# A change to a kernel

A Trainium2 kernel in raw Bass. Each change is traced through the code before it is run; then its result is given, and at the end why.

## The inputs

The reference program's inputs, by name, type and shape:

~~~text
x: float32 [2, 2048, 512]
ctx_1024: float32 [2, 128, 512]
mask_BxSxS2_ik1: int32 [2, 2048, 128]
L0_xattn_Wq: float32 [512, 1024]
L0_xattn_bq: float32 [1024]
L0_xattn_Wk: float32 [512, 1024]
L0_xattn_bk: float32 [1024]
L0_xattn_Wv: float32 [512, 1024]
L0_xattn_bv: float32 [1024]
L0_xattn_Wo: float32 [1024, 512]
L0_xattn_bo: float32 [512]
L0_xattn_gamma: float32 [512]
L0_xattn_beta: float32 [512]
L1_xattn_Wq: float32 [512, 512]
L1_xattn_Wk: float32 [512, 512]
L1_xattn_Wv: float32 [512, 512]
L1_xattn_Wo: float32 [512, 512]
L1_xattn_bo: float32 [512]
L1_xattn_ln_gamma: float32 [512]
L1_xattn_ln_beta: float32 [512]
~~~

## The kernel

This version passes the check below. Parts that the changes do not touch are left out, as marked.

~~~python
import math
from contextlib import ExitStack
import numpy as np
import concourse.bass as bass
from concourse import mybir
P = 128
B, S, D, KEYS = 2, 2048, 512, 128
H0, DK0 = 16, 64
H1, DK1 = 16, 32
E0, E1 = H0 * DK0, H1 * DK1
QB = 512
NB = B * S // QB
NBB = NB // B
QT = QB // P
KC = D // P
C0, C1 = E0 // P, E1 // P
HC0, HC1 = P // DK0, P // DK1
G = 4
HG = H0 // G
LN_EPS = 1e-5
SUM_EPS = 1e-15
SCALE1 = 1.0 / math.sqrt(DK1)
HEADROOM = 40.0
TW = C0 * P
def cross_attention_program(nc, x_t, x_n, mask_t, ctx_t, wq0, wk0, wv0, wo0, wq1, wk1, wv1, wo1,
# ... lines 26 to 28 left out
    ALU, ACT, AX = mybir.AluOpType, mybir.ActivationFunctionType, mybir.AxisListType
    u_dram = nc.dram_tensor("u_dram", [NB, QT, P, TW], f32, kind="Internal").ap()
    sums_dram = nc.dram_tensor("sums_dram", [NB, H0, QB], f32, kind="Internal").ap()
    r_dram = nc.dram_tensor("r_dram", [NB, QT, H0, P], f32, kind="Internal").ap()
    xb_dram = nc.dram_tensor("xb_dram", [NB, QT, P, D], f32, kind="Internal").ap()
    with ExitStack() as ctx:
        def sb(stack, name, shape, dt=f32):
            return stack.enter_context(nc.sbuf_tensor(name, shape, dt))
        def sem(name):
            return ctx.enter_context(nc.semaphore(name))
        regions, t = [], {}
        def region(kib, *layouts):
            for layout in layouts:
                with ExitStack() as stack:
                    layout(stack)
            sb(ctx, f"region{len(regions)}", [P, kib * 256])
            regions.append(kib)
        def put(stack, names, shape, dt=f32):
            for name in names.split():
                t[name] = sb(stack, name, shape, dt)
        def skip(stack, kib):
            sb(stack, f"skip{len(regions)}_{len(t)}_{kib}", [P, kib * 256])
        def named(names):
            return (t[name] for name in names.split())
# ... lines 53 to 86 left out
        region(8, lambda k: put(k, "x_raw", [P, KC, QB]), lambda k: put(k, "z0", [P, QT, D]))
        region(32, lambda k: (put(k, "wk1_sb wv1_sb", [P, KC, E1]), put(k, "xn", [P, QT, D]),
                              put(k, "mask_raw", [P, QB], i32), put(k, "mask_f", [P, QB]),
                              put(k, "sums_out", [P, QB]), put(k, "den", [P, NB // 2, P])),
               lambda k: put(k, "bv_sb", [P, E0]),
               lambda k: (put(k, "wq1_hi wq1_lo", [P, KC, E1], f32r), put(k, "wo1_hi wo1_lo", [P, C1, D], f32r)))
        region(4, lambda k: put(k, "ctx_sb", [P, KC, B * KEYS]), lambda k: put(k, "den1", [P, QB]))
        region(2, lambda k: put(k, "bo0_b", [P, D]), lambda k: put(k, "be1_b", [P, D]))
        k1_hi, k1_lo, v1, ctx_sb, summer, hs1, ident = named("k1_hi k1_lo v1 ctx_sb summer hs1 ident")
        g0_b, bb1_b, g1_b, be1_b, g0_col, b0_col, bq_sb, bk_sb, bq1_sb = named(
            "g0_b bb1_b g1_b be1_b g0_col b0_col bq_sb bk_sb bq1_sb")
        maxes, mx1, sh1, m_all, tile_mx, top, neg_mx, eps, m_eps, low_rows, top1 = named(
            "maxes mx1 sh1 m_all tile_mx top neg_mx eps m_eps low_rows top1")
        st0, st1, mv0, mv1, vs0, vs1, rs0, rs1, nu0, nu1, nm0, nm1, mhalf = named(
            "st0 st1 mv0 mv1 vs0 vs1 rs0 rs1 nu0 nu1 nm0 nm1 mhalf")
        wq0_hi, wq0_lo, wo0_hi, wo0_lo, scores, wk0_sb, wv0_sb = named(
            "wq0_hi wq0_lo wo0_hi wo0_lo scores wk0_sb wv0_sb")
        a1_hi, a1_lo, a1_raw, r1_hi, r1_split, s_stage = named("a1_hi a1_lo a1_raw r1_hi r1_split s_stage")
        q0_hi, q0_lo, yt_hi, yt_lo, q1_hi, q1_lo, r_first = named(
            "q0_hi q0_lo yt_hi yt_lo q1_hi q1_lo r_first")
        k0_hi, k0_lo, x_hi, x_lo, a_lo, a_hi, a_raw, wo_stage = named(
            "k0_hi k0_lo x_hi x_lo a_lo a_hi a_raw wo_stage")
        v0, u_out, w_stage, resid, z1, r_bc, x_raw, z0 = named("v0 u_out w_stage resid z1 r_bc x_raw z0")
        wk1_sb, wv1_sb, xn, mask_raw, mask_f, sums_out, den, bv_sb = named(
            "wk1_sb wv1_sb xn mask_raw mask_f sums_out den bv_sb")
        wq1_hi, wq1_lo, wo1_hi, wo1_lo, bo0_b, den1 = named("wq1_hi wq1_lo wo1_hi wo1_lo bo0_b den1")
        beta0_b, sel1_raw = w_stage[:, 0:D], w_stage[:, D:D + C1 * P]
        bank = [ctx.enter_context(nc.psum_tensor(f"bank{n}", [P, 512], f32)) for n in range(8)]
        A_BANKS, L0_BANKS = [bank[1], bank[0]], [bank[0], *bank[2:5]]
        U_BANKS, SUM_BANK = bank[5:7], bank[7]
        MAX_BANK, K1_BANKS = bank[2], [bank[1], bank[0], *bank[3:5]]
        Z_BANKS, TQ_BANKS, L_BANKS = bank[0:2], bank[2:4], bank[4:8]
        SUM1_BANK = TQ_BANKS[1]
        MAX1_BANKS = [Z_BANKS[0], Z_BANKS[1], Z_BANKS[1], L_BANKS[0]]
        def max1_bank(i, c):
            return Z_BANKS[0] if i == NB - 1 and c == C1 - 1 else MAX1_BANKS[c]
        LAST_BANKS = [[*TQ_BANKS, *Z_BANKS], [*TQ_BANKS, *L_BANKS[0:2]]]
        def sems(names):
            return (sem(name) for name in names.split())
        k0_loaded = [sem(f"k0_loaded{n}") for n in range(4)]
        v0_loaded, wq0_loaded, kv1_loaded, small_loaded, consts_loaded = sems(
            "v0_loaded wq0_loaded kv1_loaded small_loaded consts_loaded")
        x_loaded, mask_loaded, xn_loaded, xb_stored, u_stored, sums_stored = sems(
            "x_loaded mask_loaded xn_loaded xb_stored u_stored sums_stored")
        wo0_loaded, w1_loaded, den_loaded, r_stored = sems("wo0_loaded w1_loaded den_loaded r_stored")
        first_loaded = [sem(f"first_loaded{n}") for n in range(QT)]
        u_loaded = [sem(f"u_loaded{n}") for n in range(QT)]
        xb_loaded = [sem(f"xb_loaded{n}") for n in range(QT)]
        r_loaded = [sem(f"r_loaded{n}") for n in range(2)]
        sel_loaded, be1_loaded, out_stored = sems("sel_loaded be1_loaded out_stored")
        kv_psum_ready, k_hi_ready, kv_done, wq0_hi_ready, wq0_ready = sems(
            "kv_psum_ready k_hi_ready kv_done wq0_hi_ready wq0_ready")
        kv1_psum_ready, k1_hi_ready, kv1_done = sems("kv1_psum_ready k1_hi_ready kv1_done")
        x_hi_ready, x_ready, mask_ready, xb_ready = sems("x_hi_ready x_ready mask_ready xb_ready")
        q_psum_ready, q_hi_ready, q_ready, logits_ready, masked_ready = sems(
            "q_psum_ready q_hi_ready q_ready logits_ready masked_ready")
        tile_max_ready, max_row_ready, top_ready, all_max_ready, run_max_ready, shift_ready = sems(
            "tile_max_ready max_row_ready top_ready all_max_ready run_max_ready shift_ready")
        exp_ready, probs_ready, u_psum_ready, sums_psum_ready, u_saved = sems(
            "exp_ready probs_ready u_psum_ready sums_psum_ready u_saved")
        m_eps_ready, mhalf_ready, eps_ready, den_ready, rec_ready = sems(
            "m_eps_ready mhalf_ready eps_ready den_ready rec_ready")
        wo0_hi_ready, wo0_ready, w1_hi_ready, w1_ready, bb1_ready, hs_ready, bq1_psum_ready, bq1_ready = sems(
            "wo0_hi_ready wo0_ready w1_hi_ready w1_ready bb1_ready hs_ready bq1_psum_ready bq1_ready")
        attn0_ready, a0_hi_ready, a0_ready, o0_ready = sems("attn0_ready a0_hi_ready a0_ready o0_ready")
        z0_ready, bn0_ready, mv0_ready, var0_ready, nu0_ready, rstd0_ready, nm0_ready, n0_ready = sems(
            "z0_ready bn0_ready mv0_ready var0_ready nu0_ready rstd0_ready nm0_ready n0_ready")
        rg_ready, resid_ready = sems("rg_ready resid_ready")
        yt_psum_ready, yt_hi_ready, yt_ready, q1_psum_ready, q1_hi_ready, q1_ready = sems(
            "yt_psum_ready yt_hi_ready yt_ready q1_psum_ready q1_hi_ready q1_ready")
        logits1_ready, scores1_ready, max_row1_ready, top1_ready, amax1_ready, shift1_ready, probs1_ready = sems(
            "logits1_ready scores1_ready max_row1_ready top1_ready amax1_ready shift1_ready probs1_ready")
        sums1_psum_ready, den1_ready, rec1_ready, r1_hi_ready, r1_ready, bc1_ready, u1_psum_ready, u1_saved = sems(
            "sums1_psum_ready den1_ready rec1_ready r1_hi_ready r1_ready bc1_ready u1_psum_ready u1_saved")
        attn1_ready, a1_hi_ready, a1_ready, o1_ready = sems("attn1_ready a1_hi_ready a1_ready o1_ready")
        z1_ready, bn1_ready, mv1_ready, var1_ready, nu1_ready, rstd1_ready, nm1_ready, n1_ready = sems(
            "z1_ready bn1_ready mv1_ready var1_ready nu1_ready rstd1_ready nm1_ready n1_ready")
        ng1_ready, out_ready, last_ready = sems("ng1_ready out_ready last_ready")
        first_scaled = sem("first_scaled")
        block = ctx.enter_context(nc.Block())
        def heads(c):
            return range(HC1 * c, HC1 * (c + 1))
        def qcols(n):
            return slice(n * P, (n + 1) * P)
        def f(ap):
            return ap.bitcast(f32)
        @block.sync
        def _(sp):
            def chunks(w):
                return w.rearrange("(c p) n -> p c n", p=P)
            def load_x(i):
                if i > 0:
                    sp.wait_ge(x_ready, i)
                sp.dma_start(x_raw[:], x_t[i].rearrange("(c p) n -> p c n", p=P)).then_inc(x_loaded, 16)
            def load_mask(i):
                if i > 0:
                    sp.wait_ge(mask_ready, i)
                sp.dma_start(mask_raw[:], mask_t[i]).then_inc(mask_loaded, 16)
            def load_xn(i):
                if i > 0:
                    sp.wait_ge(xb_stored, 16 * i)
                sp.dma_start(xn[:], x_n[i].rearrange("(t p) n -> p t n", p=P)).then_inc(xn_loaded, 16)
            def store_xb(i):
                sp.wait_ge(xb_ready, i + 1)
                sp.dma_start(xb_dram[i].rearrange("t p n -> p t n"), xn[:]).then_inc(xb_stored, 16)
            def store_u(i):
                sp.wait_ge(u_saved, (C0 + 1) * i + C0)
                sp.dma_start(u_dram[i].rearrange("t p n -> p t n"),
                             u_out[:].rearrange("p t c q -> p t (c q)")).then_inc(u_stored, 16)
            def store_sums(i):
                sp.wait_ge(u_saved, (C0 + 1) * (i + 1))
                for g in range(G):
                    first = C0 * (g % 2) + g // 2
                    sp.dma_start(sums_dram[i, first:first + 2 * HG - 1:2, :],
                                 sums_out[32 * g:32 * g + HG, :]).then_inc(sums_stored, 16)
            def load_den(i):
                sp.wait_ge(sums_stored, 16 * G * (i + 1))
                for n in range(QT):
                    first = 64 * (i % 2) + H0 * n
                    sp.dma_start(den[first:first + H0, i // 2, :],
                                 sums_dram[i, :, qcols(n)]).then_inc(den_loaded, 16)
            def store_r(i):
                half = slice(64 * (i % 2), 64 * (i % 2) + 64)
                sp.dma_start(r_dram[i].rearrange("t r q -> (t r) q"), den[half, i // 2, :]).then_inc(r_stored, 16)
            sp.dma_start(ctx_sb[:], chunks(ctx_t)).then_inc(k0_loaded[0], 16)
            for n in range(4):
                cols = slice(n * E0 // 4, (n + 1) * E0 // 4)
                sp.dma_start(wk0_sb[:, :, cols], chunks(wk0)[:, :, cols]).then_inc(k0_loaded[n], 16)
            for dst, src in ((bk_sb, bk0), (bq_sb, bq0), (summer, sum_sel), (low_rows, low_row)):
                sp.dma_start(dst[:], src).then_inc(small_loaded, 16)
            sp.dma_start(bv_sb[:], bv0.partition_broadcast(P)).then_inc(small_loaded, 16)
            sp.dma_start(w_stage[:].rearrange("p (c n) -> p c n", c=KC), chunks(wq0)).then_inc(wq0_loaded, 16)
            sp.dma_start(wv0_sb[:], chunks(wv0)).then_inc(v0_loaded, 16)
            load_x(0)
            load_mask(0)
            load_xn(0)
            for dst, src in ((bo0_b, bo0), (g0_b, gamma0), (bb1_b, bo1), (g1_b, gamma1)):
                sp.dma_start(dst[:], src.partition_broadcast(P)).then_inc(consts_loaded, 16)
            for dst, src in ((ident, identity), (g0_col, gcol0), (b0_col, bcol0)):
                sp.dma_start(dst[:], src).then_inc(consts_loaded, 16)
            sp.wait_ge(wq0_ready, 1)
            sp.dma_start(sel1_raw, head_sel).then_inc(sel_loaded, 16)
            sp.dma_start(beta0_b, beta0.partition_broadcast(P)).then_inc(consts_loaded, 16)
            load_x(1)
            store_xb(0)
            load_xn(1)
            load_mask(1)
            load_x(2)
            sp.wait_ge(kv_done, C0 + B * E0 // 512)
            for dst, src in ((wk1_sb, wk1), (wv1_sb, wv1)):
                sp.dma_start(dst[:], chunks(src)).then_inc(kv1_loaded, 16)
            for i in range(1, NB):
                if i + 2 < NB:
                    load_x(i + 2)
                if i + 1 < NB:
                    load_mask(i + 1)
                if i == NB - 1:
                    sp.wait_ge(q_psum_ready, C0 * NB)
                    sp.dma_start(wo_stage[:].rearrange("p (c n) -> p c n", c=C0), chunks(wo0)).then_inc(wo0_loaded, 16)
                store_u(i - 1)
                store_sums(i - 1)
                store_xb(i)
                if i + 1 < NB:
                    load_xn(i + 1)
                load_den(i - 1)
            def load_u(i, n):
                if i > 0:
                    sp.wait_ge(o0_ready, QT * (i - 1) + n + 1)
                sp.dma_start(a_raw[:, n, :], u_dram[i, n]).then_inc(u_loaded[n], 16)
            def load_r(i, n):
                slot = n % 2
                sp.wait_ge(attn0_ready, QT * i + n - 1)
                for half in range(2):
                    sp.dma_start(r_bc[half * DK0:(half + 1) * DK0, slot, :],
                                 r_dram[i, n, half * C0:(half + 1) * C0, :].rearrange("r q -> (r q)")
                                 .partition_broadcast(DK0)).then_inc(r_loaded[slot], 16)
            def load_xb(i, n):
                if i > 0:
                    sp.wait_ge(yt_psum_ready, QT * (i - 1) + n + 1)
                    sp.wait_ge(rg_ready, 2 * (i - 1) + n // 2 + 1)
                sp.dma_start(z0[:, n, :], xb_dram[i, n]).then_inc(xb_loaded[n], 16)
            def store_out(i):
                sp.wait_ge(out_ready, 2 * (i + 1))
                sp.dma_start(out[i].rearrange("(t p) n -> p t n", p=P), z1[:]).then_inc(out_stored, 16)
            sp.wait_ge(logits_ready, H0 * NB)
            sp.wait_ge(u_stored, 16 * (NB - 1))
            for n in range(QT):
                load_u(0, n)
            sp.wait_ge(rec_ready, 1)
            store_r(0)
            sp.wait_ge(r_stored, 16)
            for n in range(QT):
                for half in range(2):
                    sp.dma_start(r_first[half * DK0:(half + 1) * DK0, n, :],
                                 r_dram[0, n, half * C0:(half + 1) * C0, :].rearrange("r q -> (r q)")
                                 .partition_broadcast(DK0)).then_inc(first_loaded[n], 16)
            sp.wait_ge(x_ready, NB)
            sp.wait_ge(xb_stored, 16 * NB)
            for n in range(QT):
                load_xb(0, n)
            sp.dma_start(be1_b[:], beta1.partition_broadcast(P)).then_inc(be1_loaded, 16)
            sp.wait_ge(u_psum_ready, C0 * NB)
            sp.wait_ge(sums_psum_ready, NB)
            sp.dma_start(s_stage[:, 0:2048].rearrange("p (c n) -> p c n", c=KC), chunks(wq1)).then_inc(w1_loaded, 16)
            sp.dma_start(s_stage[:, 2048:4096].rearrange("p (c n) -> p c n", c=C1), chunks(wo1)).then_inc(w1_loaded, 16)
            store_sums(NB - 1)
            store_u(NB - 1)
            load_den(NB - 1)
            for i in range(1, NB):
                sp.wait_ge(rec_ready, i + 1)
                store_r(i)
            sp.wait_ge(u_stored, 16 * NB)
            sp.wait_ge(r_stored, 16 * NB)
            for i in range(NB + 1):
                more = i + 1 < NB
                if more:
                    for n in (0, 1):
                        load_u(i + 1, n)
                        load_r(i + 1, n)
                if i >= 2:
                    store_out(i - 2)
                if more:
                    for n in (2, 3):
                        load_u(i + 1, n)
                        load_r(i + 1, n)
                    for n in range(QT):
                        load_xb(i + 1, n)
            for n in (1, 0, 2, 3):
                sp.wait_ge(*((out_ready, 2 * (NB - 1) + 1) if n == 0 else (last_ready, n)))
                sp.dma_start(out[NB - 1].rearrange("(t p) n -> p t n", p=P)[:, n, :],
                             z1[:, n, :]).then_inc(out_stored, 16)
            sp.wait_ge(out_stored, 16 * (NB - 1 + QT))
        @block.tensor
        def _(pe):
            def key_product(dst, w, c):
                for k in range(KC):
                    last = nc.tensor.matmul(dst[:, 0:B * KEYS], w[:, k, c * P:(c + 1) * P], ctx_sb[:, k, :],
                                            start=(k == 0), stop=(k == KC - 1))
                return last
            def value_product(dst, w, b, n):
                for k in range(KC):
                    last = nc.tensor.matmul(dst[:], ctx_sb[:, k, b * KEYS:(b + 1) * KEYS],
                                            w[:, k, n * 512:(n + 1) * 512], start=(k == 0), stop=(k == KC - 1))
                return last
            def split_product(dst, lhs, rhs, first, last):
                (lh, ll), (rh, rl) = lhs, rhs
                nc.tensor.matmul(dst, lh, rl, start=first, stop=False)
                nc.tensor.matmul(dst, ll, rh, start=False, stop=False)
                return nc.tensor.matmul(dst, lh, rh, start=False, stop=last)
            def max_row0(i):
                pe.wait_ge(tile_max_ready, i + 1)
                nc.tensor.transpose(MAX_BANK[0:1, 0:P], tile_mx[:], ident[:]).then_inc(max_row_ready, 1)
            def max_spread0(i):
                pe.wait_ge(top_ready, i + 1)
                nc.tensor.matmul(MAX_BANK[:, P:P + 1], top[0:1, :].to_broadcast([1, P]), ident[0:1, 0:1],
                                 start=True, stop=True).then_inc(all_max_ready, 1)
            def queries0(i):
                pe.wait_ge(x_ready, i + 1)
                for c in range(C0):
                    if C0 * i + c >= 2:
                        pe.wait_ge(q_ready, C0 * i + c - 1)
                    if c == 1 and i > 0:
                        pe.wait_ge(masked_ready, H0 * i - HC0)
                    for k in range(KC):
                        cols = slice(c * P, (c + 1) * P)
                        last = split_product(A_BANKS[c % 2][:], (wq0_hi[:, k, cols], wq0_lo[:, k, cols]),
                                             (x_hi[:, k, :], x_lo[:, k, :]), k == 0, k == KC - 1)
# ... lines 354 to 358 left out
            def logits0(i, c):
                ks = slice(i // NBB * KEYS, (i // NBB + 1) * KEYS)
                pe.wait_ge(q_ready, C0 * (i + 1))
                if not (i == 0 and c < 2):
                    pe.wait_ge(masked_ready, H0 * i + HC0 * (c - 1))
                for n, (kk, qq) in enumerate(((k0_hi, q0_lo), (k0_lo, q0_hi), (k0_hi, q0_hi))):
                    for a in range(HC0):
                        r = slice(a * DK0, (a + 1) * DK0)
                        last = nc.tensor.matmul(L0_BANKS[(HC0 * c + a) % 4][:], kk[r, c, ks], qq[r, c, :],
                                                start=(n == 0), stop=(n == 2))
                        if n == 2:
                            last.then_inc(logits_ready, 1)
            def row_sums(dst, j):
                for g in range(G):
                    last = nc.tensor.matmul(dst[32 * g:32 * g + 32, :], summer[:, j, :],
                                            scores[:, G * j + g, :], start=(j == 0), stop=(j == HG - 1))
                return last
# ... lines 376 to 454 left out
            def queries1(i, c):
                pe.wait_ge(yt_ready, QT * (i + 1))
                if c >= 2:
                    pe.wait_ge(q1_ready, C1 * i + c - 1)
                for k in range(KC):
                    cols = slice(c * P, (c + 1) * P)
                    last = split_product(TQ_BANKS[c % 2][:], (wq1_hi[:, k, cols], wq1_lo[:, k, cols]),
                                         (yt_hi[:, k, :], yt_lo[:, k, :]), k == 0, k == KC - 1)
                last.then_inc(q1_psum_ready, 1)
            def logits1(i, c):
                ks = slice(i // NBB * KEYS, (i // NBB + 1) * KEYS)
                pe.wait_ge(q1_ready, C1 * i + c + 1)
                if c == 0:
# ... lines 468 to 471 left out
                for n, (kk, qq) in enumerate(((k1_hi, q1_lo), (k1_lo, q1_hi), (k1_hi, q1_hi))):
                    for g in range(HC1):
                        if n == 0 and c >= 1:
                            pe.wait_ge(scores1_ready, H1 * i + HC1 * (c - 1) + g + 1)
                        r = slice(g * DK1, (g + 1) * DK1)
                        last = nc.tensor.matmul(L_BANKS[g][:], kk[r, c, ks], qq[r, c, :],
                                                start=(n == 0), stop=(n == 2))
                        if n == 2:
                            last.then_inc(logits1_ready, 1)
            def max_row1(i, c):
                if c == 0:
                    pe.wait_ge(*((z1_ready, QT * (i - 1) + 3) if i > 0 else (z0_ready, 3)))
                elif c == 1:
                    pe.wait_ge(*((z1_ready, QT * i) if i > 0 else (z0_ready, 4)))
                elif c == 2:
                    pe.wait_ge(shift1_ready, C1 * i + 2)
                pe.wait_ge(scores1_ready, H1 * i + HC1 * (c + 1))
                nc.tensor.transpose(max1_bank(i, c)[0:HC1, 0:P], mx1[:, HC1 * c:HC1 * (c + 1)],
                                    ident[:]).then_inc(max_row1_ready, 1)
            def max_spread1(i, c):
                pe.wait_ge(top1_ready, C1 * i + c + 1)
                nc.tensor.matmul(max1_bank(i, c)[:, P + HC1 * c:P + HC1 * (c + 1)],
                                 top1[0:HC1, c:c + 1].to_broadcast([HC1, P]), ident[0:HC1, 0:HC1],
                                 start=True, stop=True).then_inc(amax1_ready, 1)
            def sums1(i, c):
                pe.wait_ge(probs1_ready, H1 * i + HC1 * (c + 1))
                if c == 0:
                    pe.wait_ge(q1_ready, C1 * (i + 1))
                last = row_sums(SUM1_BANK, c)
                if c == C1 - 1:
                    last.then_inc(sums1_psum_ready, 1)
# ... lines 503 to 514 left out
            def spread1(i, c):
                pe.wait_ge(r1_ready, i + 1)
                if c >= 2:
                    pe.wait_ge(attn1_ready, C1 * i + c - 1)
                nc.tensor.matmul(TQ_BANKS[c % 2][:], hs1[:, c, :], r1_split[:],
                                 start=True, stop=True).then_inc(bc1_ready, 1)
            def spread_last(half, c):
                pe.wait_ge(r1_ready, NB + half)
                if half == 0 and c == 2:
                    pe.wait_ge(shift1_ready, C1 * NB)
                if half == 1:
                    pe.wait_ge(*((attn1_ready, C1 * (NB - 1) + c + 1) if c < 2 else (u1_saved, C1 * NB)))
                cols = slice(half * QB // 2, (half + 1) * QB // 2)
                nc.tensor.matmul(LAST_BANKS[half][c][:, cols], hs1[:, c, :], r1_split[:, cols],
                                 start=True, stop=True).then_inc(bc1_ready, 1)
            def output1(i, n):
# ... lines 531 to 538 left out
                for c in range(C1):
                    last = split_product(Z_BANKS[n % 2][:], (a1_hi[:, c, qcols(n)], a1_lo[:, c, qcols(n)]),
                                         (wo1_hi[:, c, :], wo1_lo[:, c, :]), c == 0, c == C1 - 1)
                last.then_inc(o1_ready, 1)
            for i in range(NB):
# ... lines 544 to 575 left out
                if i == 0:
                    for b in range(B):
                        pe.wait_ge(*((kv1_done, C1) if b == 0 else (u_saved, (C0 + 1) * NB)))
                        value_product(L_BANKS[b], wv1_sb, b, 0).then_inc(kv1_psum_ready, 1)
                    pe.wait_ge(w1_loaded, 32)
                    for c in range(C1):
                        for k in range(KC):
# ... lines 583 to 629 left out
        def _(act):
# ... lines 631 to 638 left out
            def x_high(i):
                act.wait_ge(x_loaded, 16 * (i + 1))
                if i > 0:
                    act.wait_ge(q_psum_ready, C0 * i)
                nc.scalar.activation(x_hi[:], x_raw[:], ACT.Copy).then_inc(x_hi_ready, 1)
            def mask_float(i):
                act.wait_ge(mask_loaded, 16 * (i + 1))
                if i > 0:
                    act.wait_ge(probs_ready, HG * i)
                nc.scalar.activation(mask_f[:], mask_raw[:], ACT.Copy).then_inc(mask_ready, 1)
            def q_high(i, c):
                act.wait_ge(q_psum_ready, C0 * i + c + 1)
                nc.scalar.activation(q0_hi[:, c, :], A_BANKS[c % 2][:], ACT.Identity,
                                     bias=bq_sb[:, c:c + 1]).then_inc(q_hi_ready, 1)
            def exponential(i, j):
                act.wait_ge(shift_ready, i + 1)
                four = scores[:, HG * j:HG * (j + 1), :]
                nc.scalar.activation(four, four, ACT.Exp, bias=neg_mx[:]).then_inc(exp_ready, 1)
            def wo0_high(half):
                act.wait_ge(wo0_loaded, 16)
                nc.scalar.activation(wo0_hi[:, 4 * half:4 * half + 4, :].rearrange("p c n -> p (c n)"),
                                     wo_stage[:, 2048 * half:2048 * (half + 1)], ACT.Copy).then_inc(wo0_hi_ready, 1)
            def save_u(i, first=0, last=C0):
                if i > 0:
                    act.wait_ge(u_stored, 16 * i)
                    act.wait_ge(sums_stored, 16 * G * i)
                else:
# ... lines 666 to 697 left out
            def k1_high(j):
                act.wait_ge(kv1_psum_ready, j + 1)
                nc.scalar.activation(k1_hi[:, j, :], K1_BANKS[j][:, 0:B * KEYS], ACT.Copy).then_inc(k1_hi_ready, 1)
            def a0_high(i, n):
                act.wait_ge(attn0_ready, QT * i + n + 1)
                nc.scalar.activation(a_hi[:, n, :], a_raw[:, n, :], ACT.Copy).then_inc(a0_hi_ready, 1)
            def normal0(i, n):
                act.wait_ge(nm0_ready, 2 * i + n // 2 + 1)
                nc.scalar.activation(z0[:, n, :], z0[:, n, :], ACT.Identity, bias=nm0[:, n:n + 1],
                                     scale=rs0[:, n:n + 1]).then_inc(n0_ready, 1)
            def yt_high(i, n):
                act.wait_ge(yt_psum_ready, QT * i + n + 1)
                nc.scalar.activation(yt_hi[:, :, qcols(n)], TQ_BANKS[n % 2][:].rearrange("p (c q) -> p c q", c=KC),
                                     ACT.Copy).then_inc(yt_hi_ready, 1)
            def q1_high(i, c):
                act.wait_ge(q1_psum_ready, C1 * i + c + 1)
                nc.scalar.activation(q1_hi[:, c, :], TQ_BANKS[c % 2][:], ACT.Identity,
                                     bias=bq1_sb[:, c:c + 1]).then_inc(q1_hi_ready, 1)
            def exponential1(i, h):
                act.wait_ge(shift1_ready, C1 * i + h // HC1 + 1)
                nc.scalar.activation(scores[:, h, :], scores[:, h, :], ACT.Exp, bias=sh1[:, h:h + 1],
                                     scale=SCALE1).then_inc(probs1_ready, 1)
            def save_u1(i, c):
                act.wait_ge(u1_psum_ready, C1 * i + max(c + 1, 3))
                nc.scalar.activation(a1_raw[:, c, :], L_BANKS[c][:], ACT.Copy).then_inc(u1_saved, 1)
            def a1_high(i, c):
                act.wait_ge(attn1_ready, C1 * i + c + 1)
                nc.scalar.activation(a1_hi[:, c, :], a1_raw[:, c, :], ACT.Copy).then_inc(a1_hi_ready, 1)
            def normal1(i, n):
                act.wait_ge(nm1_ready, i + 1)
                nc.scalar.activation(z1[:, n, :], z1[:, n, :], ACT.Identity, bias=nm1[:, n:n + 1],
                                     scale=rs1[:, n:n + 1]).then_inc(n1_ready, 1)
# ... lines 730 to 744 left out
            for i in range(NB):
# ... lines 746 to 750 left out
                else:
                    act.wait_ge(w1_loaded, 32)
                    for k in range(KC):
                        nc.scalar.activation(wq1_hi[:, k, :], s_stage[:, k * E1:(k + 1) * E1], ACT.Copy,
# ... lines 755 to 800 left out
            for half in range(2):
                cols = slice(half * QB // 2, (half + 1) * QB // 2)
                for c in range(C1):
                    act.wait_ge(attn1_ready, C1 * (i + half) + c + 1)
# ... lines 805 to 807 left out
        def _(dve):
# ... lines 809 to 817 left out
            for n in range(B * E0 // 512):
                dve.wait_ge(kv_psum_ready, C0 + n + 1)
                cols = slice((n % 2) * 512, (n % 2 + 1) * 512)
                nc.vector.tensor_tensor(v0[:, n // 2, cols], bank[n][:], bv_sb[:, cols], ALU.add).then_inc(kv_done, 1)
            def q_low(i, c):
                dve.wait_ge(q_hi_ready, C0 * i + c + 1)
                nc.vector.scalar_tensor_tensor(out=q0_lo[:, c, :], in0=A_BANKS[c % 2][:],
                                               scalar=bq_sb[:, c:c + 1], in1=f(q0_hi[:, c, :]),
                                               op0=ALU.add, op1=ALU.subtract).then_inc(q_ready, 1)
            def mask_scores(i):
                dve.wait_ge(mask_ready, i + 1)
                for h in range(H0):
                    dve.wait_ge(logits_ready, H0 * i + h + 1)
                    nc.vector.nop(nofuse=True)
                    nc.vector.tensor_tensor_reduce(out=scores[:, h, :], in0=L0_BANKS[h % 4][:], in1=mask_f[:],
                                                   scale=1.0, scalar=-3e38, op0=ALU.mult, op1=ALU.max,
                                                   accum_out=maxes[:, h:h + 1]).then_inc(masked_ready, 1)
            def running_max(i):
                dve.wait_ge(masked_ready, H0 * (i + 1))
                nc.vector.reduce_max(tile_mx[:], maxes[:], AX.X).then_inc(tile_max_ready, 1)
                dve.wait_ge(max_row_ready, i + 1)
                nc.vector.reduce_max(top[0:1, :], MAX_BANK[0:1, 0:P], AX.X).then_inc(top_ready, 1)
                if i + 1 < NB:
                    q_low(i + 1, 0)
                dve.wait_ge(all_max_ready, i + 1)
                now = m_all[:, i:i + 1]
                if i == 0:
                    nc.vector.tensor_copy(now, MAX_BANK[:, P:P + 1]).then_inc(run_max_ready, 1)
                else:
                    nc.vector.tensor_tensor(now, m_all[:, i - 1:i], MAX_BANK[:, P:P + 1],
                                            ALU.max).then_inc(run_max_ready, 1)
                dve.wait_ge(run_max_ready, i + 1)
                nc.vector.tensor_scalar(neg_mx[:], now, -1.0, None, ALU.mult).then_inc(shift_ready, 1)
            def mask_probs(i, j):
                dve.wait_ge(exp_ready, HG * i + j + 1)
                four = scores[:, HG * j:HG * (j + 1), :]
                nc.vector.tensor_tensor(four, four, mask_f[:].unsqueeze(1).to_broadcast([P, HG, QB]),
                                        ALU.mult).then_inc(probs_ready, 1)
            for c in range(C0):
                q_low(0, c)
            for i in range(NB - 1):
                mask_scores(i)
                running_max(i)
                for c in range(1, C0):
                    q_low(i + 1, c)
                    if 2 <= c < HG + 2:
                        mask_probs(i, c - 2)
            mask_scores(NB - 1)
            running_max(NB - 1)
            nc.vector.tensor_scalar(m_eps[:], m_all[:, NB - 1:NB], math.log(SUM_EPS), None,
                                    ALU.add).then_inc(m_eps_ready, 1)
            def divisors0(*blocks):
                for i in blocks:
                    dve.wait_ge(eps_ready, 1)
                    dve.wait_ge(den_loaded, 16 * QT * (i + 1))
                    half = slice(64 * (i % 2), 64 * (i % 2) + 64)
                    nc.vector.tensor_scalar(den[half, i // 2, :], den[half, i // 2, :], eps[half, i:i + 1], None,
                                            ALU.add).then_inc(den_ready, 1)
            def factors0(part, groups, blocks, done):
                dve.wait_ge(den_ready, done)
                nc.vector.reciprocal(den[part, groups, :], den[part, groups, :]).then_inc(rec_ready, blocks)
            def attention_first(n):
                dve.wait_ge(u_loaded[n], 16)
                dve.wait_ge(first_loaded[n], 32)
                nc.vector.tensor_tensor(a_raw[:, n, :], a_raw[:, n, :], r_first[:, n, :],
                                        ALU.mult).then_inc(attn0_ready, 1)
            def k1_low(j):
                dve.wait_ge(k1_hi_ready, j + 1)
                nc.vector.tensor_tensor(k1_lo[:, j, :], K1_BANKS[j][:, 0:B * KEYS], f(k1_hi[:, j, :]),
                                        ALU.subtract).then_inc(kv1_done, 1)
            divisors0(0)
            factors0(slice(0, 64), 0, 1, 1)
            mask_probs(NB - 1, 0)
            k1_low(0)
            mask_probs(NB - 1, 1)
            k1_low(1)
            mask_probs(NB - 1, 2)
            attention_first(0)
            mask_probs(NB - 1, 3)
            attention_first(1)
            k1_low(2)
            k1_low(3)
            attention_first(2)
            attention_first(3)
            divisors0(1)
            factors0(slice(64, P), 0, 1, 2)
            divisors0(2, 3, 4, 5)
            factors0(slice(0, P), slice(1, 3), 4, 6)
            divisors0(6)
            factors0(slice(0, 64), 3, 1, 7)
            def rows0(i, n):
                dve.wait_ge(o0_ready, QT * i + n + 1)
                dve.wait_ge(xb_loaded[n], 16 * (i + 1))
                nc.vector.tensor_tensor(z0[:, n, :], Z_BANKS[n % 2][:], z0[:, n, :], ALU.add).then_inc(z0_ready, 1)
            def statistics0(i, n):
                dve.wait_ge(z0_ready, QT * i + n + 1)
                nc.vector.bn_stats(st0[:, n, :], z0[:, n, :]).then_inc(bn0_ready, 1)
            def moments0(i, n):
                dve.wait_ge(bn0_ready, QT * i + n + 1)
                nc.vector.nop(nofuse=True)
                nc.vector.bn_aggr(mv0[:, n, :], st0[:, n, :]).then_inc(mv0_ready, 1)
            def yt_low(i, n):
                dve.wait_ge(yt_hi_ready, QT * i + n + 1)
                nc.vector.tensor_tensor(yt_lo[:, :, qcols(n)], TQ_BANKS[n % 2][:].rearrange("p (c q) -> p c q", c=KC),
                                        f(yt_hi[:, :, qcols(n)]), ALU.subtract).then_inc(yt_ready, 1)
            def q1_low(i, c):
                dve.wait_ge(q1_hi_ready, C1 * i + c + 1)
                nc.vector.scalar_tensor_tensor(out=q1_lo[:, c, :], in0=TQ_BANKS[c % 2][:], scalar=bq1_sb[:, c:c + 1],
                                               in1=f(q1_hi[:, c, :]), op0=ALU.add,
                                               op1=ALU.subtract).then_inc(q1_ready, 1)
            def scores_and_max1(i, h):
                dve.wait_ge(logits1_ready, H1 * i + h + 1)
                nc.vector.tensor_scalar(scores[:, h, :], L_BANKS[h % HC1][:], 1.0, -3e38,
                                        ALU.mult, ALU.max, accum_out=mx1[:, h:h + 1]).then_inc(scores1_ready, 1)
            def head_max(i, c):
                dve.wait_ge(max_row1_ready, C1 * i + c + 1)
                nc.vector.reduce_max(top1[0:HC1, c:c + 1], max1_bank(i, c)[0:HC1, 0:P], AX.X).then_inc(top1_ready, 1)
            def shift1(i, c):
                dve.wait_ge(amax1_ready, C1 * i + c + 1)
                hs = slice(HC1 * c, HC1 * (c + 1))
                nc.vector.tensor_scalar(sh1[:, hs], max1_bank(i, c)[:, P + HC1 * c:P + HC1 * (c + 1)],
                                        -SCALE1, HEADROOM, ALU.mult, ALU.add).then_inc(shift1_ready, 1)
            def divisors1(i):
                dve.wait_ge(sums1_psum_ready, i + 1)
                nc.vector.tensor_scalar(den1[:], SUM1_BANK[:], 1e-36, None, ALU.max).then_inc(den1_ready, 1)
                dve.wait_ge(den1_ready, i + 1)
                nc.vector.reciprocal(den1[:], den1[:]).then_inc(rec1_ready, 1)
                dve.wait_ge(rec1_ready, i + 1)
                dve.wait_ge(u1_psum_ready, C1 * (i + 1))
                nc.vector.tensor_copy(r1_hi[:], den1[:]).then_inc(r1_hi_ready, 1)
                dve.wait_ge(r1_hi_ready, i + 1)
                nc.vector.scalar_tensor_tensor(out=r1_split[:], in0=f(r1_hi[:]), scalar=low_rows[:], in1=den1[:],
                                               op0=ALU.mult, op1=ALU.add).then_inc(r1_ready, 1)
            def attention1(i, c):
                dve.wait_ge(bc1_ready, C1 * i + c + 1)
                dve.wait_ge(u1_saved, C1 * i + c + 1)
                nc.vector.tensor_tensor(a1_raw[:, c, :], a1_raw[:, c, :], TQ_BANKS[c % 2][:],
                                        ALU.mult).then_inc(attn1_ready, 1)
            def rows1(i, n):
                dve.wait_ge(o1_ready, QT * i + n + 1)
                dve.wait_ge(resid_ready, 2 * i + n // 2 + 1)
                if n == 0:
                    if i > 0:
                        dve.wait_ge(out_stored, 16 * i)
                    else:
                        dve.wait_ge(u_stored, 16 * NB)
                nc.vector.tensor_tensor(z1[:, n, :], Z_BANKS[n % 2][:], resid[:, n, :], ALU.add).then_inc(z1_ready, 1)
            def statistics1(i, n):
                dve.wait_ge(z1_ready, QT * i + n + 1)
                nc.vector.bn_stats(st1[:, n, :], z1[:, n, :]).then_inc(bn1_ready, 1)
            def moments1(i, n):
                dve.wait_ge(bn1_ready, QT * i + n + 1)
                nc.vector.nop(nofuse=True)
                nc.vector.bn_aggr(mv1[:, n, :], st1[:, n, :]).then_inc(mv1_ready, 1)
            for i in range(NB):
                before = i > 0
                if before:
                    shift1(i - 1, 1)
                    scores_and_max1(i - 1, H1 - 4)
                    scores_and_max1(i - 1, H1 - 3)
                    head_max(i - 1, 2)
                    scores_and_max1(i - 1, H1 - 2)
                    scores_and_max1(i - 1, H1 - 1)
                    shift1(i - 1, 2)
                rows0(i, 0)
                statistics0(i, 0)
                moments0(i, 0)
                if i == 0:
                    divisors0(NB - 1)
                    factors0(slice(64, P), NB // 2 - 1, 1, NB)
                if before:
                    head_max(i - 1, 3)
                    shift1(i - 1, 3)
                rows0(i, 1)
                statistics0(i, 1)
                moments0(i, 1)
                if before:
                    divisors1(i - 1)
                    attention1(i - 1, 0)
                    attention1(i - 1, 1)
                rows0(i, 2)
                if before:
                    attention1(i - 1, 2)
                    attention1(i - 1, 3)
                statistics0(i, 2)
                moments0(i, 2)
                if i == 0:
                    dve.wait_ge(r_stored, 16 * NB)
                    dve.wait_ge(sums_stored, 16 * G * NB)
                    dve.wait_ge(probs_ready, HG * NB)
                    dve.wait_ge(w1_hi_ready, KC + 1)
                    nc.vector.tensor_tensor(wo1_lo[:].rearrange("p c n -> p (c n)"), s_stage[:, 2048:4096],
                                            f(wo1_hi[:]).rearrange("p c n -> p (c n)"),
                                            ALU.subtract).then_inc(w1_ready, 1)
                rows0(i, 3)
                statistics0(i, 3)
                moments0(i, 3)
                yt_low(i, 0)
                yt_low(i, 1)
                if i == 0:
                    for b in range(B):
                        dve.wait_ge(kv1_psum_ready, C1 + b + 1)
                        nc.vector.tensor_copy(v1[:, b, :], L_BANKS[b][:]).then_inc(kv1_done, 1)
                    for k in range(KC):
                        last = nc.vector.scalar_tensor_tensor(out=wq1_lo[:, k, :], in0=s_stage[:, k * E1:(k + 1) * E1],
                                                              scalar=g0_col[:, k:k + 1], in1=f(wq1_hi[:, k, :]),
                                                              op0=ALU.mult, op1=ALU.subtract)
                    last.then_inc(w1_ready, 1)
                    dve.wait_ge(bq1_psum_ready, 1)
                    nc.vector.tensor_copy(bq1_sb[:], L_BANKS[2][:, 0:C1]).then_inc(bq1_ready, 1)
                if before:
                    for n in (0, 1):
                        rows1(i - 1, n)
                        statistics1(i - 1, n)
                yt_low(i, 2)
                yt_low(i, 3)
                if before:
                    rows1(i - 1, 2)
                    statistics1(i - 1, 2)
                q1_low(i, 0)
                if before:
# ... lines 1039 to 1072 left out
            for half in range(2):
                cols = slice(half * QB // 2, (half + 1) * QB // 2)
                nc.vector.reciprocal(den1[:, cols], den1[:, cols]).then_inc(rec1_ready, 1)
                dve.wait_ge(rec1_ready, NB + half)
# ... lines 1077 to 1098 left out
        def _(pool):
            def x_low(i):
                pool.wait_ge(x_hi_ready, i + 1)
                nc.gpsimd.tensor_tensor(x_lo[:], x_raw[:], f(x_hi[:]), ALU.subtract).then_inc(x_ready, 1)
            def x_and_bias(i):
                pool.wait_ge(xn_loaded, 16 * (i + 1))
                nc.gpsimd.tensor_tensor(xn[:], xn[:], bo0_b[:].unsqueeze(1).to_broadcast([P, QT, D]),
                                        ALU.add).then_inc(xb_ready, 1)
# ... lines 1107 to 1116 left out
            for half in range(2):
                pool.wait_ge(wo0_hi_ready, half + 1)
                cs = slice(4 * half, 4 * half + 4)
                nc.gpsimd.tensor_tensor(wo0_lo[:, cs, :].rearrange("p c n -> p (c n)"),
                                        wo_stage[:, 2048 * half:2048 * (half + 1)],
                                        f(wo0_hi[:, cs, :]).rearrange("p c n -> p (c n)"),
                                        ALU.subtract).then_inc(wo0_ready, 1)
            def attention0(i, n):
                pool.wait_ge(u_loaded[n], 16 * (i + 1))
                pool.wait_ge(r_loaded[n % 2], 32 * (2 * (i - 1) + n // 2 + 1))
                nc.gpsimd.tensor_tensor(a_raw[:, n, :], a_raw[:, n, :], r_bc[:, n % 2, :],
                                        ALU.mult).then_inc(attn0_ready, 1)
            def a0_low(i, n):
                pool.wait_ge(a0_hi_ready, QT * i + n + 1)
                nc.gpsimd.tensor_tensor(a_lo[:, n, :], a_raw[:, n, :], f(a_hi[:, n, :]),
                                        ALU.subtract).then_inc(a0_ready, 1)
            def a1_low(i, c):
                pool.wait_ge(a1_hi_ready, C1 * i + c + 1)
                nc.gpsimd.tensor_tensor(a1_lo[:, c, :], a1_raw[:, c, :], f(a1_hi[:, c, :]),
                                        ALU.subtract).then_inc(a1_ready, 1)
            def scales0(i, half):
                ts, step = slice(2 * half, 2 * half + 2), 2 * i + half + 1
                pool.wait_ge(mv0_ready, QT * i + 2 * half + 2)
                nc.gpsimd.nop(nofuse=True)
# ... lines 1141 to 1150 left out
            def scales1(i):
                pool.wait_ge(mv1_ready, QT * (i + 1))
                nc.gpsimd.nop(nofuse=True)
                nc.gpsimd.tensor_scalar(vs1[:], mv1[:, :, 1], LN_EPS, 1.0, ALU.add, ALU.mult).then_inc(var1_ready, 1)
                nc.gpsimd.tensor_scalar(nu1[:], mv1[:, :, 0], -1.0, 1.0, ALU.mult, ALU.mult).then_inc(nu1_ready, 1)
                pool.wait_ge(var1_ready, i + 1)
                nc.gpsimd.tensor_tensor(rs1[:], vs1[:], mhalf[:], ALU.pow).then_inc(rstd1_ready, 1)
                pool.wait_ge(rstd1_ready, i + 1)
                pool.wait_ge(nu1_ready, i + 1)
                nc.gpsimd.tensor_tensor(nm1[:], nu1[:], rs1[:], ALU.mult).then_inc(nm1_ready, 1)
            def scale_last(n):
                one, step = slice(n, n + 1), NB + n
                pool.wait_ge(mv1_ready, QT * (NB - 1) + n + 1)
                nc.gpsimd.nop(nofuse=True)
# ... lines 1165 to 1175 left out
            def tiles(half):
                return slice(2 * half, 2 * half + 2)
            def wide(row):
                return row[:].unsqueeze(1).to_broadcast([P, 2, D])
            def resid_scale(i, half):
                pool.wait_ge(n0_ready, QT * i + 2 * half + 2)
                if i > 0:
                    pool.wait_ge(z1_ready, QT * (i - 1) + 2 * half + 2)
                nc.gpsimd.tensor_tensor(resid[:, tiles(half), :], z0[:, tiles(half), :], wide(g0_b),
                                        ALU.mult).then_inc(rg_ready, 1)
            def resid_bias(i, half):
                pool.wait_ge(rg_ready, 2 * i + half + 1)
                nc.gpsimd.tensor_tensor(resid[:, tiles(half), :], resid[:, tiles(half), :], wide(bb1_b),
                                        ALU.add).then_inc(resid_ready, 1)
            def out_scale(i, half):
                pool.wait_ge(n1_ready, QT * i + 2 * half + 2)
                nc.gpsimd.tensor_tensor(z1[:, tiles(half), :], z1[:, tiles(half), :], wide(g1_b),
                                        ALU.mult).then_inc(ng1_ready, 1)
            def out_bias(i, half):
                if i == 0 and half == 0:
                    pool.wait_ge(be1_loaded, 16)
                pool.wait_ge(ng1_ready, 2 * i + half + 1)
                nc.gpsimd.tensor_tensor(z1[:, tiles(half), :], z1[:, tiles(half), :], wide(be1_b),
                                        ALU.add).then_inc(out_ready, 1)
# ... lines 1200 to 1232 left out
            for half in range(2):
                cols = slice(half * QB // 2, (half + 1) * QB // 2)
                for c in range(C1):
                    pool.wait_ge(a1_hi_ready, C1 * (i + half) + c + 1)
# ... lines 1237 to 1246 left out
def kernel(x, ctx_1024, mask_BxSxS2_ik1, L0_xattn_Wq, L0_xattn_bq, L0_xattn_Wk, L0_xattn_bk, L0_xattn_Wv,
# ... lines 1248 to 1262 left out
    def columns(v, chunks):
        return np.asarray(v).reshape(chunks, P).T
# ... lines 1265 to 1278 left out
    args = [nc.dram_tensor(k, a.shape, mybir.dt.from_np(a.dtype), kind="ExternalInput").ap()
            for k, a in arrays.items()]
    out = nc.dram_tensor("out", (NB, QB, D), mybir.dt.float32, kind="ExternalOutput").ap()
# ... lines 1282 to 1285 left out
~~~

## The check

Each version is built for the chip and then run in the instruction-level simulator with its race detector on. The run must end, and the outputs must be finite and agree with the reference within bounds. A version can fail by a data race, a semaphore race, a deadlock, NaN or inf, wrong values, a read of memory that it has not written, or a refusal by the build. The simulator fills memory that was never written with NaN and refuses most reads of bytes that still belong to an earlier tile. The race detector takes semaphore waits and drains, with what follows from them, as order. Queue order serves between TensorE's matmuls and transposes, except in the row-tile case below; on another engine it does not order a compute instruction's write after an earlier compute instruction's read, whatever the distance. It also counts as data races, when nothing orders them, two engines on one PSUM bank and 32-partition quadrant, reads included; two matmuls from different row tiles of one tiling mode into one bank and quadrant; and two Pool instructions in which different Q7 cores both read or both write the same 16 partitions, the cores being counted from each operand's start partition. A wait on an engine's compute instruction covers its earlier compute instructions. Most reads of SBUF or PSUM bytes last written under another tensor's name are refused, padding included.

## Change 1, to the kernel above

~~~diff
--- before.py
+++ after.py
@@ -128,7 +128,8 @@
             "v0_loaded wq0_loaded kv1_loaded small_loaded consts_loaded")
         x_loaded, mask_loaded, xn_loaded, xb_stored, u_stored, sums_stored = sems(
             "x_loaded mask_loaded xn_loaded xb_stored u_stored sums_stored")
-        wo0_loaded, w1_loaded, den_loaded, r_stored = sems("wo0_loaded w1_loaded den_loaded r_stored")
+        wo0_loaded, w1_loaded, r_stored = sems("wo0_loaded w1_loaded r_stored")
+        den_loaded = [sem(f"den_loaded{n}") for n in range(2)]
         first_loaded = [sem(f"first_loaded{n}") for n in range(QT)]
         u_loaded = [sem(f"u_loaded{n}") for n in range(QT)]
         xb_loaded = [sem(f"xb_loaded{n}") for n in range(QT)]
@@ -204,7 +205,7 @@
                 for n in range(QT):
                     first = 64 * (i % 2) + H0 * n
                     sp.dma_start(den[first:first + H0, i // 2, :],
-                                 sums_dram[i, :, qcols(n)]).then_inc(den_loaded, 16)
+                                 sums_dram[i, :, qcols(n)]).then_inc(den_loaded[i % 2], 16)
             def store_r(i):
                 half = slice(64 * (i % 2), 64 * (i % 2) + 64)
                 sp.dma_start(r_dram[i].rearrange("t r q -> (t r) q"), den[half, i // 2, :]).then_inc(r_stored, 16)
@@ -243,12 +244,13 @@
                 if i == NB - 1:
                     sp.wait_ge(q_psum_ready, C0 * NB)
                     sp.dma_start(wo_stage[:].rearrange("p (c n) -> p c n", c=C0), chunks(wo0)).then_inc(wo0_loaded, 16)
+                if i > 1:
+                    load_den(i - 2)
                 store_u(i - 1)
                 store_sums(i - 1)
                 store_xb(i)
                 if i + 1 < NB:
                     load_xn(i + 1)
-                load_den(i - 1)
             def load_u(i, n):
                 if i > 0:
                     sp.wait_ge(o0_ready, QT * (i - 1) + n + 1)
@@ -270,16 +272,18 @@
                 sp.dma_start(out[i].rearrange("(t p) n -> p t n", p=P), z1[:]).then_inc(out_stored, 16)
             sp.wait_ge(logits_ready, H0 * NB)
             sp.wait_ge(u_stored, 16 * (NB - 1))
-            for n in range(QT):
-                load_u(0, n)
+            load_u(0, 0)
             sp.wait_ge(rec_ready, 1)
             store_r(0)
+            for n in range(1, QT):
+                load_u(0, n)
             sp.wait_ge(r_stored, 16)
             for n in range(QT):
                 for half in range(2):
                     sp.dma_start(r_first[half * DK0:(half + 1) * DK0, n, :],
                                  r_dram[0, n, half * C0:(half + 1) * C0, :].rearrange("r q -> (r q)")
                                  .partition_broadcast(DK0)).then_inc(first_loaded[n], 16)
+            load_den(NB - 2)
             sp.wait_ge(x_ready, NB)
             sp.wait_ge(xb_stored, 16 * NB)
             for n in range(QT):
@@ -292,17 +296,24 @@
             store_sums(NB - 1)
             store_u(NB - 1)
             load_den(NB - 1)
-            for i in range(1, NB):
+            sp.wait_ge(rec_ready, 2)
+            store_r(1)
+            sp.wait_ge(r_stored, 16 * 2)
+            for i in range(2, NB - 1):
                 sp.wait_ge(rec_ready, i + 1)
                 store_r(i)
-            sp.wait_ge(u_stored, 16 * NB)
-            sp.wait_ge(r_stored, 16 * NB)
             for i in range(NB + 1):
                 more = i + 1 < NB
                 if more:
                     for n in (0, 1):
                         load_u(i + 1, n)
                         load_r(i + 1, n)
+                if i == 0:
+                    sp.wait_ge(rec_ready, NB)
+                    store_r(NB - 1)
+                if i == 1:
+                    sp.wait_ge(u_stored, 16 * NB)
+                    sp.wait_ge(r_stored, 16 * NB)
                 if i >= 2:
                     store_out(i - 2)
                 if more:
@@ -869,7 +880,7 @@
             def divisors0(*blocks):
                 for i in blocks:
                     dve.wait_ge(eps_ready, 1)
-                    dve.wait_ge(den_loaded, 16 * QT * (i + 1))
+                    dve.wait_ge(den_loaded[i % 2], 16 * QT * (i // 2 + 1))
                     half = slice(64 * (i % 2), 64 * (i % 2) + 64)
                     nc.vector.tensor_scalar(den[half, i // 2, :], den[half, i // 2, :], eps[half, i:i + 1], None,
                                             ALU.add).then_inc(den_ready, 1)
@@ -892,8 +903,8 @@
             mask_probs(NB - 1, 1)
             k1_low(1)
             mask_probs(NB - 1, 2)
+            mask_probs(NB - 1, 3)
             attention_first(0)
-            mask_probs(NB - 1, 3)
             attention_first(1)
             k1_low(2)
             k1_low(3)
@@ -982,15 +993,15 @@
                 rows0(i, 0)
                 statistics0(i, 0)
                 moments0(i, 0)
-                if i == 0:
-                    divisors0(NB - 1)
-                    factors0(slice(64, P), NB // 2 - 1, 1, NB)
                 if before:
                     head_max(i - 1, 3)
                     shift1(i - 1, 3)
                 rows0(i, 1)
                 statistics0(i, 1)
                 moments0(i, 1)
+                if i == 0:
+                    divisors0(NB - 1)
+                    factors0(slice(64, P), NB // 2 - 1, 1, NB)
                 if before:
                     divisors1(i - 1)
                     attention1(i - 1, 0)
~~~

### Trace

1. Hunks in diff order.
   - `den_loaded` becomes two semaphores.
   - `load_den(i)` increments `den_loaded[i % 2]`.
   - In the SP loop, `load_den(i - 1)` at the end becomes `load_den(i - 2)` before `store_u(i - 1)`.
   - `load_u(0, 0)` comes first, then `rec_ready` and `store_r(0)`, then the other `load_u(0, n)`. `load_den(NB - 2)` follows the `r_first` loads.
   - `store_r(1)` gets its own wait on `r_stored`, then `store_r(2..6)`. The waits for `u_stored` 128 and `r_stored` 128 leave the spot before the loop. `store_r(7)` goes to trip 0 and the two waits to trip 1.
   - `divisors0` waits on the parity semaphore.
   - `mask_probs(7, 3)` moves before `attention_first(0)`.
   - `divisors0(7)` and its `factors0` move behind `moments0(0, 1)`.

2. Constants: NB=8, QT=4, G=4, C0=8, C1=4. Each `load_den` adds 4·16=64. The even semaphore receives blocks 0, 2, 4, 6 and reaches 64, 128, 192, 256. The odd one receives blocks 1, 3, 5, 7 likewise. The wait `16 * QT * (i // 2 + 1)` gives 64 for i=0 and 1, 192 for i=4, 256 for i=6 and 7. Calls: i=2..7 in the SP loop give `load_den(0..5)`, then 6, then 7. Each block is loaded once, in ascending order, so the counts close.

3. Can an increment of block 2 meet the wait meant for block 0? `load_den(2)` sits in SP trip 4, two trips after `load_den(0)`. The Trainium skill's DMA page warns that two DMAs in flight sharing one semaphore can fill each other's count. The old form shared one semaphore among all blocks, adjacent ones included. The split puts a whole block's other traffic between sharers. In trip 3, `load_xn(4)` waits for `xb_stored` 64, and in trip 4 `load_den(2)` begins with the wait `sums_stored` 192; both belong to DMAs issued on SP after `load_den(0)`. A completion wait there is no strict proof for block 0's own DMAs. The exposure is nevertheless narrower than in the version given as passing, whose adjacent blocks shared the semaphore. It is a residual risk, not a finding.

4. Does `load_den(i - 2)` read finished sums? It waits for `sums_stored` 64·(i−1). At i=2 that is 64, from `store_sums(0)` in trip 1. At i=7 it is 384, from `store_sums(5)` in trip 6. `load_den(6)` waits for 448, supplied in trip 7, and `load_den(7)` for 512, supplied just before it. The next `store_sums` is not yet issued at any of these waits, so only the intended increments can meet them.

5. Are the `den` slices free? `load_den(6)` writes `den[0:64, 3, :]` while DVE may work on groups 0, 1 or 2; `factors0(slice(0, P), slice(1, 3), 4, 6)` covers groups 1 and 2 only. `load_den(7)` writes `den[64:128, 3, :]`. No bytes are shared.

6. Could the start of phase two deadlock? `rec_ready` 1 needs `divisors0(0)`, which needs `den_loaded[0]` 64 (issued in trip 2) and `eps_ready`. Neither awaits `load_u(0, 1..3)`. `attention_first(0)` needs `u_loaded[0]` and `first_loaded[0]`, both issued after `rec_ready` 1. `mask_probs(7, 3)` needs only `exp_ready` 32. `divisors0(6)` comes later on DVE, and its DMA is issued right after the `r_first` loads. No cycle appears.

7. `rec_ready` totals 1+1+4+1+1=8. SP waits for 2, then 3 to 7 for `store_r(2..6)`, all reached before the DVE loop. In trip 0 SP needs `o0_ready` 1 and 2 and `attn0_ready` 3 and 4, then `rec_ready` 8. DVE reaches `factors0(slice(64, P), 3, 1, 8)` after `rows0(0, 1)`, which needs `o0_ready` 2 and `xb_loaded[1]`, the latter issued earlier. DVE next waits for `r_stored` 128 before `wo1_lo`, and `store_r(7)` depends only on `rec_ready` 8. This chain ends. output0 is partly left out, so its waits rest on the printed consumers.

8. Are `r_dram` reads ordered? `load_r(1, n)` reads block 1; `store_r(0)` was awaited at 16 and `store_r(1)` at 32 before any later store was issued. In trip 1, `load_r(2, 0)` and `load_r(2, 1)` come before the moved `sp.wait_ge(r_stored, 16 * NB)`. Does anything order `store_r(2)` before them? At the end of trip 0, `load_xb(1, 2)` waits for `rg_ready` 2. That comes from `resid_scale(0, 1)`, which waits for `n0_ready` 4, then `nm0_ready` 2, and `scales0(0, 1)` waits for `mv0_ready` 4. `moments0(0, 3)` follows `dve.wait_ge(r_stored, 16 * NB)` on DVE. All eight stores are therefore complete before trip 1, and the order holds through that chain.

9. `wo1_lo` takes 24 to 32 KiB of the 32 KiB region, over `mask_raw`, `mask_f`, `sums_out` and `den`. Its writer still waits for `r_stored` 128, `sums_stored` 512 and `probs_ready` 32. The moved `divisors0(7)` precedes it in DVE order, and `r_stored` 128 covers the last `den` reader and hence the reciprocal.

10. Are `u_dram` reads ordered? Blocks 0 to 6 are covered by `u_stored` 112. Block 7 is loaded in trip 6, after the 128 wait in trip 1.

11. What else did the old `u_stored` 128 wait protect? `store_u(7)` reads `u_out`, and `load_r(1, 0)` in trip 0 now writes `r_bc` without that wait. `rows1(0, 0)` keeps its own `dve.wait_ge(u_stored, 16 * NB)` for `z1`, so that tensor is covered. Whether `r_bc` or `resid` shares bytes with `u_out` is set in left-out lines 53 to 86. If `r_bc` did share them, the new `r_stored` 32 wait belongs to a later SP DMA, and by the Trainium skill's DMA page that is no completion order for `store_u(7)`. The printed lines do not show an overlap, so this stays the largest open risk.

12. Moving `mask_probs(7, 3)` earlier touches `scores` and `mask_f` only; `attention_first(0)` touches `a_raw` and `r_first`. `attn0_ready` still counts n=0 to 3 in order. Each added semaphore has its increments and waits under the new names, and no use of the bare `den_loaded` remains in the printed lines.

13. Weighing: counts, deadlock chains and DRAM order close. The riskiest new access is `load_r(2, 0)` before the moved wait, closed by `dve.wait_ge(r_stored, 16 * NB)` through `mv0_ready` and `rg_ready`. The next is `load_r(1, 0)` beside `store_u(7)`, whose layout is unseen; a data race would be the first failure if they overlap. The forecast is that the version passes, with moderate confidence.

Verdict before the run: it passes the check (chance of passing: 62 in 100).

### Result

The version passed the check. It also gave the right result on a Trainium2 chip.

## Why change 1 passed

A near version failed with a semaphore race:

~~~text
SemaphoreRace: DVE (I-7220) waits for semaphore $117 den_loaded >= 448, which can be met by SP (I-255) (incremented it to 400), SP (I-256) (incremented it to 416), SP (I-257) (incremented it to 432), SP (I-258) (incremented it to 448) and also by SP (I-260) (incremented it to 464), SP (I-261) (incremented it to 480), SP (I-262) (incremented it to 496), SP (I-263) (incremented it to 512): on hardware the wait may pass after either.
~~~

From that version to this one (the hunks that bear on the fault; 3 others are left out):

~~~diff
--- before.py
+++ after.py
@@ -129,5 +129,6 @@
         x_loaded, mask_loaded, xn_loaded, xb_stored, u_stored, sums_stored = sems(
             "x_loaded mask_loaded xn_loaded xb_stored u_stored sums_stored")
-        wo0_loaded, w1_loaded, den_loaded, r_stored = sems("wo0_loaded w1_loaded den_loaded r_stored")
+        wo0_loaded, w1_loaded, r_stored = sems("wo0_loaded w1_loaded r_stored")
+        den_loaded = [sem(f"den_loaded{n}") for n in range(2)]
         first_loaded = [sem(f"first_loaded{n}") for n in range(QT)]
         u_loaded = [sem(f"u_loaded{n}") for n in range(QT)]
@@ -205,5 +206,5 @@
                     first = 64 * (i % 2) + H0 * n
                     sp.dma_start(den[first:first + H0, i // 2, :],
-                                 sums_dram[i, :, qcols(n)]).then_inc(den_loaded, 16)
+                                 sums_dram[i, :, qcols(n)]).then_inc(den_loaded[i % 2], 16)
             def store_r(i):
                 half = slice(64 * (i % 2), 64 * (i % 2) + 64)
@@ -283,4 +284,5 @@
                                  r_dram[0, n, half * C0:(half + 1) * C0, :].rearrange("r q -> (r q)")
                                  .partition_broadcast(DK0)).then_inc(first_loaded[n], 16)
+            load_den(NB - 2)
             sp.wait_ge(x_ready, NB)
             sp.wait_ge(xb_stored, 16 * NB)
@@ -294,11 +296,11 @@
             store_sums(NB - 1)
             store_u(NB - 1)
-            load_den(NB - 2)
             load_den(NB - 1)
-            for i in range(1, NB):
+            sp.wait_ge(rec_ready, 2)
+            store_r(1)
+            sp.wait_ge(r_stored, 16 * 2)
+            for i in range(2, NB - 1):
                 sp.wait_ge(rec_ready, i + 1)
                 store_r(i)
-            sp.wait_ge(u_stored, 16 * NB)
-            sp.wait_ge(r_stored, 16 * NB)
             for i in range(NB + 1):
                 more = i + 1 < NB
@@ -873,5 +881,5 @@
                 for i in blocks:
                     dve.wait_ge(eps_ready, 1)
-                    dve.wait_ge(den_loaded, 16 * QT * (i + 1))
+                    dve.wait_ge(den_loaded[i % 2], 16 * QT * (i // 2 + 1))
                     half = slice(64 * (i % 2), 64 * (i % 2) + 64)
                     nc.vector.tensor_scalar(den[half, i // 2, :], den[half, i // 2, :], eps[half, i:i + 1], None,
~~~

The place most easily broken is the count that `divisors0` awaits for blocks 6 and 7.

In the near version `load_den(NB - 2)` and `load_den(NB - 1)` stood back to back on one `den_loaded`. The message names it: `>= 448`, block 6's 64·7, could be met by I-255 to I-258 or by I-260 to I-263. The only wait inside `load_den(7)`, `sums_stored` 512, concerned stores issued before `load_den(6)`, so it said nothing about block 6's loads.

Now block 6 counts to 256 on the even semaphore and block 7 to 256 on the odd one. Block 6 is also loaded before `store_sums(NB - 1)`, so the 512 wait follows it. Either edit alone: not run.

Blocks sharing a parity stay apart. `load_den(5)` waits `sums_stored` 384, from `store_sums(5)` issued after `load_den(4)`; `load_den(6)` waits 448, from stores issued after `load_den(5)`.

The Trainium skill's DMA page denies FIFO completion per issuing engine, so a store on few SDMA engines proves less there. But `xb_stored` 112 and 128 await 128-partition stores on 16 engines, whose strongly ordered increments follow the writes of `load_den(4)` and `load_den(5)`.

The trace in hindsight. The forecast was right. Steps 2 and 4 carried it: counts 64 to 256 per parity and the `sums_stored` waits recount correctly.

Step 3, "no strict proof for block 0's own DMAs", is false: `xb_stored` 64 covers the earlier `load_den(0)`, since `xb_stored` comes from a 16-engine store.

Step 11, "no completion order for `store_u(7)`", is false: `r_stored` 32 awaits `store_r(1)`, a 64-partition, 16-engine DMA issued after `store_u(7)`, so that store is covered whatever the layout.

Step 6, "both issued after `rec_ready` 1", is false for `u_loaded[0]`: SP issues `load_u(0, 0)` before `sp.wait_ge(rec_ready, 1)`, and only the `first_loaded[0]` loads come after it. The finding of no cycle stands.

Steps 7, 8 and 11 touched partly or wholly left-out lines. The result settles the doubts over shared counts and the unseen layout for this version.

To carry over. When DMA loads that share a counting semaphore are moved together and a wait counts only the first, check that the second load's increments are ordered after the first's or after that wait, for instance, where the first load adds 16 and runs on all 16 SDMA engines, because the issuing queue, before it issues the second, waits on a DMA that it issued after the first load and that also runs on all 16. Check also that a DMA awaited in this way runs on all the SDMA engines the first one used.
